# Attention kernel rewrite: engine schedules written out in line, loads spread over three issuing engines, first pair's weighted sum done in one group per half, names tidied

A Trainium2 kernel in raw Bass, reviewed for correctness before it was run.

## The reference

~~~python
import numpy as np
import jax
import jax.numpy as jnp
def _softmax(x, axis=-1):
    return jax.nn.softmax(x, axis=axis)
def _gelu(x):
    return jax.nn.gelu(x, approximate=True)
def _silu(x):
    return jax.nn.silu(x)
def _sigmoid(x):
    return jax.nn.sigmoid(x)
def _layernorm(x, axis=-1, eps=1e-05):
    m = jnp.mean(x, axis=axis, keepdims=True)
    v = jnp.var(x, axis=axis, keepdims=True)
    return (x - m) / jnp.sqrt(v + eps)
def _scatter_add(tgt, idx, src, axis=0):
    return tgt.at[idx].add(src)
def _segment_sum(src, seg, n):
    return jax.ops.segment_sum(src, seg, n)
kernel_name = 'mk_conv_seq_d1_conv_nchw256_r4_ba75cc'
def setup_inputs(seed: int=0):
    np.random.seed(seed)
    _w = jnp.asarray
    def _rec_inputs():
        import jax
        import jax.numpy as jnp
        _gk = jax.random.key(seed)
        x = -0.0002928 + 1 * jax.random.normal(jax.random.fold_in(_gk, 1), (4, 64, 16, 16), jnp.float32)
        return x
    x = _rec_inputs()
    def _L0_conv_setup():
        import jax, jax.numpy as jnp
        import numpy as np
        key = jax.random.key(seed)
        k1, k2, k3, k4 = jax.random.split(key, 4)
        b, c, h, w = (4, 64, 16, 16)
        dim_k = 64
        x = jax.random.normal(k1, (b, c, h, w), dtype=jnp.float32)
        limit = np.sqrt(6.0 / (dim_k + c)).astype(np.float32)
        W_q = jax.random.uniform(k2, (dim_k, c), minval=-limit, maxval=limit, dtype=jnp.float32)
        W_k = jax.random.uniform(k3, (dim_k, c), minval=-limit, maxval=limit, dtype=jnp.float32)
        W_v = jax.random.uniform(k4, (dim_k, c), minval=-limit, maxval=limit, dtype=jnp.float32)
        return {'x': x, 'W_q': W_q, 'W_k': W_k, 'W_v': W_v}
    _L0_conv_all = _L0_conv_setup()
    _L0_conv_in = {k: v for k, v in _L0_conv_all.items() if k in ('W_q', 'W_k', 'W_v')}
    del _L0_conv_all
    return {'x': x, 'L0_conv_W_q': _L0_conv_in['W_q'], 'L0_conv_W_k': _L0_conv_in['W_k'], 'L0_conv_W_v': _L0_conv_in['W_v']}
def reference(x, L0_conv_W_q, L0_conv_W_k, L0_conv_W_v):
    import jax
    import jax.numpy as jnp
    def _L0_conv_ref(x, W_q, W_k, W_v):
        import jax, jax.numpy as jnp
        import numpy as np
        b, c, h, w = x.shape
        dim_k = W_q.shape[0]
        xt = x.reshape(b, c, h * w)
        Q = jnp.einsum('kc,bcn->bnk', W_q, xt)
        K = jnp.einsum('kc,bcn->bkn', W_k, xt)
        V = jnp.einsum('kc,bcn->bnk', W_v, xt)
        scores = jnp.einsum('bnk,bkm->bnm', Q, K) / jnp.sqrt(jnp.float32(dim_k))
        A = jax.nn.softmax(scores, axis=2)
        out = jnp.einsum('bnm,bmk->bnk', A, V)
        out = out.transpose(0, 2, 1).reshape(b, dim_k, h, w)
        return x + out
    def _gn(v, G=32, eps=1e-05):
        B_, C_, H_, W_ = v.shape
        g = v.reshape(B_, G, C_ // G, H_, W_)
        m = jnp.mean(g, axis=(2, 3, 4), keepdims=True)
        s = jnp.var(g, axis=(2, 3, 4), keepdims=True)
        return ((g - m) / jnp.sqrt(s + eps)).reshape(v.shape)
    def _ln_c(v, eps=1e-06):
        m = jnp.mean(v, axis=1, keepdims=True)
        s = jnp.var(v, axis=1, keepdims=True)
        return (v - m) / jnp.sqrt(s + eps)
    def _ln_t(v, eps=1e-05):
        m = jnp.mean(v, axis=-1, keepdims=True)
        s = jnp.var(v, axis=-1, keepdims=True)
        return (v - m) / jnp.sqrt(s + eps)
    def _to_tokens(v):
        B_, C_, H_, W_ = v.shape
        return v.reshape(B_, C_, H_ * W_).transpose(0, 2, 1)
    def _from_tokens(t, like):
        B_, C_, H_, W_ = like.shape
        return t.transpose(0, 2, 1).reshape(B_, C_, H_, W_)
    x = _L0_conv_ref(x, L0_conv_W_q, L0_conv_W_k, L0_conv_W_v)
    return x
_drawn_inputs = setup_inputs
def setup_inputs(seed=0):
    import zlib
    import numpy as np
    out = dict(_drawn_inputs(seed))
    spreads = {}
    factors = {}
    for name, (base, spread) in spreads.items():
        noise = np.random.default_rng([zlib.crc32(name.encode()), seed]).standard_normal(out[name].shape)
        drawn = base * np.exp(spread * noise) if base else spread * noise
        out[name] = jnp.asarray(drawn.astype(out[name].dtype))
    for name, factor in factors.items():
        out[name] = (out[name] * factor).astype(out[name].dtype)
    return out
~~~

## The kernel before

This version passed the check below.

~~~python
from contextlib import ExitStack
import concourse.bass as bass
from concourse import mybir
F32 = mybir.dt.float32
ALU = mybir.AluOpType
ACT = mybir.ActivationFunctionType
AX = mybir.AxisListType
P = 128
C = 64
D = 64
B = 4
N = 256
PAIRS = B // 2
CHUNKS = N // P
WARM = 24
BUSY2 = 2
ACT_ORDER = [("m", 1), ("z", 1), ("e", 0), ("e", 1), ("e", 2), ("e", 3), ("e", 4), ("e", 5), ("e", 6), ("e", 7), ("t", 0), ("t", 2), ("t", 4), ("t", 6)]
DVE_ORDER = [("m", 0), ("z", 0), ("l", 0), ("l", 1), ("l", 2), ("i", 0), ("l", 3), ("i", 1), ("l", 4), ("i", 2), ("l", 5), ("i", 3), ("l", 6), ("i", 4), ("l", 7), ("i", 5),
             ("v",), ("i", 6), ("t", 1), ("i", 7), ("t", 3),  ("t", 5), ("y", 0, 0, 2), ("t", 7), ("y", 1, 0, 1), ("y", 1, 1, 2)]
PE_ORDER = [("z", 0), ("z", 1), ("s", 0), ("s", 1), ("s", 2), ("s", 3), ("s", 4), ("v", 0,0), ("s", 5), ("v", 0,1), ("s", 6), ("v", 1,0), ("s", 7),("v",1,1), ("i",),  ("t", 0),
            ("t", 1), ("t", 2), ("t", 3), ("t", 4), ("o", 0, 0), ("t", 5),("o", 0, 1),  ("t", 6), ("o", 1, 0),  ("t", 7), ("o", 1, 1)]
def attention_program(nc: bass.Bass, x: bass.AP, w_qqk: bass.AP, w_v2: bass.AP, out: bass.AP):
    with ExitStack() as ctx:
        def sb(name, shape):
            return ctx.enter_context(nc.sbuf_tensor(name, shape, F32))
        def bank(name):
            return ctx.enter_context(nc.psum_tensor(name, [P, 512], F32))
        def sem(name):
            return ctx.enter_context(nc.semaphore(name))
        x_sb = sb("x_sb", [P, PAIRS, N])
        qqk_sb = sb("qqk_sb", [D, 4 * C])
        wv2_sb = sb("wv2_sb", [P, P])
        m2_sb = sb("m2_sb", [P, P])
        z_sb = sb("z_sb", [P, PAIRS, N])
        v_sb = sb("v_sb", [P, PAIRS, CHUNKS, P])
        ident = sb("ident", [P, P])
        low = sb("low", [P, B * CHUNKS])
        total = sb("total", [P, B * CHUNKS])
        inverse = sb("inverse", [P, B * CHUNKS])
        e_sb = sb("e_sb", [P, B * CHUNKS, N])
        a_sb = sb("a_sb", [P, B * CHUNKS, N])
        at_sb = sb("at_sb", [P, PAIRS, 2, CHUNKS, N])
        y_sb = sb("y_sb", [P, PAIRS, N])
        scratch = sb("scratch", [P, 1])
        banks = [bank(f"bank{i}") for i in range(8)]
        s_ps = banks[0:4]
        z_ps = banks[4:6]
        v_ps, m_ps = banks[6], banks[7]
        at_ps = [banks[4], banks[5], banks[7], banks[6]]
        o_ps = {(0, 0): banks[0][:, 0:P], (0, 1): banks[0][:, P:2 * P],
                (1, 0): banks[1][:, 0:P], (1, 1): banks[2][:, 0:P]}
        tiles = [(p, c, h) for p in range(PAIRS) for c in range(CHUNKS) for h in range(2)]
        qqk_in = sem("qqk_in")
        wv_in = sem("wv_in")
        x_in = [sem(f"x_in{p}") for p in range(PAIRS)]
        m2_zeroed = sem("m2_zeroed")
        ident_zeroed = sem("ident_zeroed")
        ident_ready = sem("ident_ready")
        m_ready = sem("m_ready")
        m2_ready = [sem(f"m2_ready{h}") for h in range(2)]
        z_ready = sem("z_ready")
        z_copied = [sem(f"z_copied{p}") for p in range(PAIRS)]
        v_ready = sem("v_ready")
        v_copied = sem("v_copied")
        scores_ready = sem("scores_ready")
        low_ready = sem("low_ready")
        exp_ready = sem("exp_ready")
        inverse_ready = sem("inverse_ready")
        softmax_ready = sem("softmax_ready")
        transposed = sem("transposed")
        at_copied = [sem(f"at_copied{t}") for t in range(len(tiles))]
        o_ready = sem("o_ready")
        y_ready = sem("y_ready")
        stored = sem("stored")
        x_pairs = x.rearrange("(p r) n -> p r n", p=PAIRS)
        out_pairs = out.rearrange("(p r) n -> p r n", p=PAIRS)
        idle_operand = nc.const_aps.tensor(1.0, [P, P], mybir.dt.bfloat16)
        block = ctx.enter_context(nc.Block())
        @block.sync
        def _(sp):
            sp.dma_start(qqk_sb[:], w_qqk).then_inc(qqk_in, 16)
            sp.dma_start(x_sb[:, 0, :], x_pairs[0]).then_inc(x_in[0], 16)
            sp.dma_start(x_sb[:, 1, :], x_pairs[1]).then_inc(x_in[1], 16)
            sp.dma_start(wv2_sb[:], w_v2).then_inc(wv_in, 16)
            sp.wait_ge(y_ready, 1)
            sp.dma_start(out_pairs[0], y_sb[:, 0, :]).then_inc(stored, 16)
            for c in range(CHUNKS):
                sp.wait_ge(y_ready, 2 + c)
                cols = slice(c * P, (c + 1) * P)
                sp.dma_start(out_pairs[1][:, cols], y_sb[:, 1, cols]).then_inc(stored, 16)
            sp.wait_ge(stored, 16 * 3)
        @block.gpsimd
        def _(pool):
            nc.gpsimd.memset(m2_sb[:], 0.0).then_inc(m2_zeroed, 1)
            nc.gpsimd.memset(ident[:], 0.0).then_inc(ident_zeroed, 1)
            pool.wait_ge(ident_zeroed, 1)
            nc.gpsimd.affine_select(out=ident[:], in_=ident[:], compare_op=ALU.not_equal, fill=1.0,
                                    base=0, pattern=[[-1, P]], channel_multiplier=1).then_inc(ident_ready, 1)
            for t in range(len(tiles)):
                pool.wait_ge(inverse_ready, t + 1)
                nc.gpsimd.tensor_scalar(a_sb[:, t, :], e_sb[:, t, :], inverse[:, t:t + 1], 1.0,
                                        ALU.mult, ALU.mult).then_inc(softmax_ready, 1)
        def at_tile(t):
            p, c, h = tiles[t]
            return at_sb[:, p, h, :, c * P:(c + 1) * P]
        @block.scalar
        def _(act):
            nc.scalar.activation(scratch[:], nc.const_aps.tensor(1.0, [P, 1], F32), ACT.Exp)
            def negate_scale(h):
                act.wait_ge(m2_zeroed, 1)
                act.wait_ge(m_ready, 1)
                rows = slice(h * C, (h + 1) * C)
                nc.scalar.mul(m2_sb[rows, rows], m_ps[rows, h * C:(h + 1) * C], -float(D) ** -0.5).then_inc(m2_ready[h], 1)
            def copy_left(p):
                act.wait_ge(z_ready, p + 1)
                nc.scalar.copy(z_sb[:, p, :], z_ps[p][:, 0:N]).then_inc(z_copied[p], 1)
            def copy_values():
                act.wait_ge(v_ready, 4)
                nc.scalar.copy(v_sb[:].rearrange("p a c k -> p (a c k)"), v_ps[:]).then_inc(v_copied, 1)
            def exponentials(t):
                act.wait_ge(low_ready, t + 1)
                nc.scalar.activation(e_sb[:, t, :], s_ps[t % 4][:, 0:N], ACT.Exp, bias=low[:, t:t + 1], scale=-1.0,
                                     accum_out=total[:, t:t + 1]).then_inc(exp_ready, 1)
            def copy_transposed(t):
                act.wait_ge(transposed, t + 1)
                nc.scalar.copy(at_tile(t), at_ps[t % 4][:, 0:N].rearrange("p (k n) -> p k n", k=CHUNKS)
                               ).then_inc(at_copied[t], 1)
            for step, *args in ACT_ORDER:
                {"e": exponentials, "v": copy_values, "t": copy_transposed, "m": negate_scale, "z": copy_left}[step](*args)
        @block.vector
        def _(dve):
            def negate_scale(h):
                dve.wait_ge(m2_zeroed, 1)
                dve.wait_ge(m_ready, 1)
                rows = slice(h * C, (h + 1) * C)
                nc.vector.tensor_scalar(m2_sb[rows, rows], m_ps[rows, h * C:(h + 1) * C], -float(D) ** -0.5, None,
                                        ALU.mult).then_inc(m2_ready[h], 1)
            def copy_left(p):
                dve.wait_ge(z_ready, p + 1)
                nc.vector.tensor_copy(z_sb[:, p, :], z_ps[p][:, 0:N]).then_inc(z_copied[p], 1)
            def least(t):
                dve.wait_ge(scores_ready, t + 1)
                nc.vector.tensor_reduce(low[:, t:t + 1], s_ps[t % 4][:, 0:N], AX.X, ALU.min).then_inc(low_ready, 1)
            def invert(t):
                dve.wait_ge(exp_ready, t + 1)
                nc.vector.reciprocal(inverse[:, t:t + 1], total[:, t:t + 1]).then_inc(inverse_ready, 1)
            def copy_values():
                dve.wait_ge(v_ready, 4)
                nc.vector.tensor_copy(v_sb[:].rearrange("p a c k -> p (a c k)"), v_ps[:]).then_inc(v_copied, 1)
            def copy_transposed(t):
                dve.wait_ge(transposed, t + 1)
                nc.vector.tensor_copy(at_tile(t), at_ps[t % 4][:, 0:N].rearrange("p (k n) -> p k n", k=CHUNKS)
                                      ).then_inc(at_copied[t], 1)
            def add_input(p, c0, c1):
                cols = slice(c0 * P, c1 * P)
                dve.wait_ge(o_ready, 2 * p + c1)
                nc.vector.tensor_tensor(y_sb[:, p, cols], (banks[0][:, 0:N] if p == 0 else o_ps[p, c0]),
                                        x_sb[:, p, cols], ALU.add).then_inc(y_ready, 1)
            for step, *args in DVE_ORDER:
                {"l": least, "i": invert, "v": copy_values, "t": copy_transposed, "y": add_input, "m": negate_scale, "z": copy_left}[step](*args)
        @block.tensor
        def _(pe):
            def keep_busy(count):
                for _ in range(count):
                    nc.tensor.matmul(s_ps[0][:, 0:P], idle_operand, idle_operand, start=True, stop=True)
            keep_busy(WARM)
            pe.wait_ge(qqk_in, 16)
            nc.tensor.matmul(m_ps[:, 0:P], qqk_sb[:, 0:2 * C], qqk_sb[:, 2 * C:4 * C],
                             start=True, stop=True).then_inc(m_ready, 1)
            def values(p, c):
                pe.wait_ge(x_in[p], 16)
                pe.wait_ge(wv_in, 16)
                at = (p * CHUNKS + c) * P
                nc.tensor.matmul(v_ps[:, at:at + P], x_sb[:, p, c * P:(c + 1) * P], wv2_sb[:],
                                 start=True, stop=True).then_inc(v_ready, 1)
            def left_side(p):
                pe.wait_ge(x_in[p], 16)
                nc.tensor.matmul(z_ps[p][:, 0:N], m2_sb[:], x_sb[:, p, :], start=True, stop=True).then_inc(z_ready, 1)
            def scores(t):
                p, c, h = tiles[t]
                pe.wait_ge(z_copied[p], 1)
                if t >= 4:
                    pe.wait_ge(exp_ready, t - 3)
                rows = slice(h * C, (h + 1) * C)
                nc.tensor.matmul(s_ps[t % 4][:, 0:N], z_sb[rows, p, c * P:(c + 1) * P], x_sb[rows, p, :],
                                 start=True, stop=True).then_inc(scores_ready, 1)
            def transpose(t):
                if t < 2:
                    pe.wait_ge(z_copied[t], 1)
                elif t == 2:
                    pe.wait_ge(m2_ready[0], 1)
                    pe.wait_ge(m2_ready[1], 1)
                elif t == 3:
                    pe.wait_ge(v_copied, 1)
                else:
                    pe.wait_ge(at_copied[t - 4], 1)
                pe.wait_ge(softmax_ready, t + 1)
                for k in range(CHUNKS):
                    mm = nc.tensor.transpose(at_ps[t % 4][:, k * P:(k + 1) * P], a_sb[:, t, k * P:(k + 1) * P], ident[:])
                mm.then_inc(transposed, 1)
            def weighted_values(p, c):
                if p == 0 and c == 0:
                    pe.wait_ge(v_copied, 1)
                    pe.wait_ge(exp_ready, 5)
                if p == 1:
                    pe.wait_ge(exp_ready, 6 + c)
                for h in range(2):
                    pe.wait_ge(at_copied[4 * p + 2 * c + h], 1)
                for k in range(CHUNKS):
                    for h in range(2):
                        mm = nc.tensor.matmul(o_ps[p, c][h * D:(h + 1) * D, :], v_sb[:, p, k, h * D:(h + 1) * D],
                                              at_sb[:, p, h, k, c * P:(c + 1) * P], start=(k == 0), stop=(k == CHUNKS - 1))
                mm.then_inc(o_ready, 1)
            keep_busy(BUSY2)
            pe.wait_ge(m2_ready[0], 1)
            pe.wait_ge(m2_ready[1], 1)
            for step, *args in PE_ORDER:
                {"z": left_side, "s": scores, "v": values, "t": transpose, "o": weighted_values, "b": keep_busy,
                 "i": lambda: pe.wait_ge(ident_ready, 1)}[step](*args)
def kernel(x, L0_conv_W_q, L0_conv_W_k, L0_conv_W_v):
    import numpy as np
    import concourse.bacc as bacc
    from concourse.bass_utils import run_bass_kernel_spmd
    shape = x.shape
    w_q, w_k, w_v = (np.asarray(w) for w in (L0_conv_W_q, L0_conv_W_k, L0_conv_W_v))
    w_v2 = np.zeros((P, P), np.float32)
    w_v2[0:C, 0:D] = w_v.T
    w_v2[C:P, D:P] = w_v.T
    arrays = {
        "x_dram": np.ascontiguousarray(np.asarray(x).reshape(B * C, N)),
        "w_qqk_dram": np.ascontiguousarray(np.concatenate([w_q, w_q, w_k, w_k], axis=1)),
        "w_v2_dram": w_v2,
    }
    nc = bacc.Bacc("TRN2", target_bir_lowering=False, num_devices=1)
    ins = [nc.dram_tensor(name, a.shape, F32, kind="ExternalInput").ap() for name, a in arrays.items()]
    out = nc.dram_tensor("out_dram", (B * D, N), F32, kind="ExternalOutput").ap()
    attention_program(nc, *ins, out)
    result = run_bass_kernel_spmd(nc, [arrays], core_ids=[0])
    return result.results[0]["out_dram"].reshape(shape)
~~~

## The change

The rewrite replaces the table-driven step orders with explicit per-engine sequences, so the schedule can be read where it runs. The four input loads are now issued from SP, ScalarE and GpSimd instead of all from SP. Three of the four value products move ahead of the score products, and the transposed-tile copies are rebalanced between ScalarE and VectorE. The first pair's weighted values become one accumulation group per half, 256 columns wide, and the mathematics is otherwise unchanged.

~~~diff
--- before.py
+++ after.py
@@ -1,64 +1,63 @@
 from contextlib import ExitStack
 import concourse.bass as bass
 from concourse import mybir
 F32 = mybir.dt.float32
+BF16 = mybir.dt.bfloat16
 ALU = mybir.AluOpType
 ACT = mybir.ActivationFunctionType
 AX = mybir.AxisListType
 P = 128
 C = 64
 D = 64
 B = 4
 N = 256
-PAIRS = B // 2
+BANK = 512
+HALVES = 2
+PAIRS = B // HALVES
 CHUNKS = N // P
-WARM = 24
-BUSY2 = 2
-ACT_ORDER = [("m", 1), ("z", 1), ("e", 0), ("e", 1), ("e", 2), ("e", 3), ("e", 4), ("e", 5), ("e", 6), ("e", 7), ("t", 0), ("t", 2), ("t", 4), ("t", 6)]
-DVE_ORDER = [("m", 0), ("z", 0), ("l", 0), ("l", 1), ("l", 2), ("i", 0), ("l", 3), ("i", 1), ("l", 4), ("i", 2), ("l", 5), ("i", 3), ("l", 6), ("i", 4), ("l", 7), ("i", 5),
-             ("v",), ("i", 6), ("t", 1), ("i", 7), ("t", 3),  ("t", 5), ("y", 0, 0, 2), ("t", 7), ("y", 1, 0, 1), ("y", 1, 1, 2)]
-PE_ORDER = [("z", 0), ("z", 1), ("s", 0), ("s", 1), ("s", 2), ("s", 3), ("s", 4), ("v", 0,0), ("s", 5), ("v", 0,1), ("s", 6), ("v", 1,0), ("s", 7),("v",1,1), ("i",),  ("t", 0),
-            ("t", 1), ("t", 2), ("t", 3), ("t", 4), ("o", 0, 0), ("t", 5),("o", 0, 1),  ("t", 6), ("o", 1, 0),  ("t", 7), ("o", 1, 1)]
-def attention_program(nc: bass.Bass, x: bass.AP, w_qqk: bass.AP, w_v2: bass.AP, out: bass.AP):
+TILES = [(p, c, h) for p in range(PAIRS) for c in range(CHUNKS) for h in range(HALVES)]
+PAIR_TILES = CHUNKS * HALVES
+T = len(TILES)
+WARM_LOADS = 24
+WARM_PRODUCT = 2
+def attention_program(nc: bass.Bass, x: bass.AP, w_qk: bass.AP, w_v2: bass.AP, out: bass.AP):
     with ExitStack() as ctx:
         def sb(name, shape):
             return ctx.enter_context(nc.sbuf_tensor(name, shape, F32))
-        def bank(name):
-            return ctx.enter_context(nc.psum_tensor(name, [P, 512], F32))
         def sem(name):
             return ctx.enter_context(nc.semaphore(name))
         x_sb = sb("x_sb", [P, PAIRS, N])
-        qqk_sb = sb("qqk_sb", [D, 4 * C])
+        qk_sb = sb("qk_sb", [D, 4 * C])
         wv2_sb = sb("wv2_sb", [P, P])
         m2_sb = sb("m2_sb", [P, P])
         z_sb = sb("z_sb", [P, PAIRS, N])
         v_sb = sb("v_sb", [P, PAIRS, CHUNKS, P])
         ident = sb("ident", [P, P])
-        low = sb("low", [P, B * CHUNKS])
-        total = sb("total", [P, B * CHUNKS])
-        inverse = sb("inverse", [P, B * CHUNKS])
-        e_sb = sb("e_sb", [P, B * CHUNKS, N])
-        a_sb = sb("a_sb", [P, B * CHUNKS, N])
-        at_sb = sb("at_sb", [P, PAIRS, 2, CHUNKS, N])
+        low = sb("low", [P, T])
+        total = sb("total", [P, T])
+        inverse = sb("inverse", [P, T])
+        e_sb = sb("e_sb", [P, T, N])
+        a_sb = sb("a_sb", [P, T, N])
+        at_sb = sb("at_sb", [P, PAIRS, HALVES, CHUNKS, N])
         y_sb = sb("y_sb", [P, PAIRS, N])
-        scratch = sb("scratch", [P, 1])
-        banks = [bank(f"bank{i}") for i in range(8)]
-        s_ps = banks[0:4]
-        z_ps = banks[4:6]
-        v_ps, m_ps = banks[6], banks[7]
-        at_ps = [banks[4], banks[5], banks[7], banks[6]]
-        o_ps = {(0, 0): banks[0][:, 0:P], (0, 1): banks[0][:, P:2 * P],
-                (1, 0): banks[1][:, 0:P], (1, 1): banks[2][:, 0:P]}
-        tiles = [(p, c, h) for p in range(PAIRS) for c in range(CHUNKS) for h in range(2)]
-        qqk_in = sem("qqk_in")
+        table_out = sb("table_out", [P, 1])
+        ones = nc.const_aps.tensor(1.0, [P, P], BF16)
+        banks = [ctx.enter_context(nc.psum_tensor(f"bank{i}", [P, BANK], F32)) for i in range(8)]
+        s_ps = [banks[t % 4][:, 0:N] for t in range(T)]
+        z_ps = [banks[4][:, 0:N], banks[5][:, 0:N]]
+        m_ps = banks[7][:, 0:P]
+        v_ps = banks[6][:]
+        at_ps = [banks[(4, 5, 7, 6)[t % 4]][:, 0:N] for t in range(T)]
+        o_ps = {(0, 0): banks[0][:, 0:N], (1, 0): banks[1][:, 0:P], (1, 1): banks[2][:, 0:P]}
+        qk_in = sem("qk_in")
         wv_in = sem("wv_in")
         x_in = [sem(f"x_in{p}") for p in range(PAIRS)]
         m2_zeroed = sem("m2_zeroed")
         ident_zeroed = sem("ident_zeroed")
         ident_ready = sem("ident_ready")
         m_ready = sem("m_ready")
-        m2_ready = [sem(f"m2_ready{h}") for h in range(2)]
+        m2_copied = [sem(f"m2_copied{h}") for h in range(HALVES)]
         z_ready = sem("z_ready")
         z_copied = [sem(f"z_copied{p}") for p in range(PAIRS)]
         v_ready = sem("v_ready")
         v_copied = sem("v_copied")
@@ -67,157 +66,182 @@
         exp_ready = sem("exp_ready")
         inverse_ready = sem("inverse_ready")
         softmax_ready = sem("softmax_ready")
         transposed = sem("transposed")
-        at_copied = [sem(f"at_copied{t}") for t in range(len(tiles))]
+        at_copied = [sem(f"at_copied{t}") for t in range(T)]
         o_ready = sem("o_ready")
         y_ready = sem("y_ready")
         stored = sem("stored")
         x_pairs = x.rearrange("(p r) n -> p r n", p=PAIRS)
         out_pairs = out.rearrange("(p r) n -> p r n", p=PAIRS)
-        idle_operand = nc.const_aps.tensor(1.0, [P, P], mybir.dt.bfloat16)
+        def half(h):
+            return slice(h * C, (h + 1) * C)
+        def chunk(c):
+            return slice(c * P, (c + 1) * P)
+        def transposed_in_sbuf(t):
+            p, c, h = TILES[t]
+            return at_sb[:, p, h, :, chunk(c)]
+        def transposed_in_psum(t):
+            return at_ps[t].rearrange("r (k n) -> r k n", k=CHUNKS)
         block = ctx.enter_context(nc.Block())
         @block.sync
         def _(sp):
-            sp.dma_start(qqk_sb[:], w_qqk).then_inc(qqk_in, 16)
-            sp.dma_start(x_sb[:, 0, :], x_pairs[0]).then_inc(x_in[0], 16)
+            sp.dma_start(qk_sb[:], w_qk).then_inc(qk_in, 16)
             sp.dma_start(x_sb[:, 1, :], x_pairs[1]).then_inc(x_in[1], 16)
-            sp.dma_start(wv2_sb[:], w_v2).then_inc(wv_in, 16)
             sp.wait_ge(y_ready, 1)
             sp.dma_start(out_pairs[0], y_sb[:, 0, :]).then_inc(stored, 16)
             for c in range(CHUNKS):
                 sp.wait_ge(y_ready, 2 + c)
-                cols = slice(c * P, (c + 1) * P)
-                sp.dma_start(out_pairs[1][:, cols], y_sb[:, 1, cols]).then_inc(stored, 16)
-            sp.wait_ge(stored, 16 * 3)
+                sp.dma_start(out_pairs[1][:, chunk(c)], y_sb[:, 1, chunk(c)]).then_inc(stored, 16)
+            sp.wait_ge(stored, 16 * (1 + CHUNKS))
         @block.gpsimd
         def _(pool):
+            pool.dma_start(wv2_sb[:], w_v2).then_inc(wv_in, 16)
             nc.gpsimd.memset(m2_sb[:], 0.0).then_inc(m2_zeroed, 1)
             nc.gpsimd.memset(ident[:], 0.0).then_inc(ident_zeroed, 1)
             pool.wait_ge(ident_zeroed, 1)
             nc.gpsimd.affine_select(out=ident[:], in_=ident[:], compare_op=ALU.not_equal, fill=1.0,
                                     base=0, pattern=[[-1, P]], channel_multiplier=1).then_inc(ident_ready, 1)
-            for t in range(len(tiles)):
+            for t in range(T):
                 pool.wait_ge(inverse_ready, t + 1)
                 nc.gpsimd.tensor_scalar(a_sb[:, t, :], e_sb[:, t, :], inverse[:, t:t + 1], 1.0,
                                         ALU.mult, ALU.mult).then_inc(softmax_ready, 1)
-        def at_tile(t):
-            p, c, h = tiles[t]
-            return at_sb[:, p, h, :, c * P:(c + 1) * P]
         @block.scalar
         def _(act):
-            nc.scalar.activation(scratch[:], nc.const_aps.tensor(1.0, [P, 1], F32), ACT.Exp)
-            def negate_scale(h):
-                act.wait_ge(m2_zeroed, 1)
-                act.wait_ge(m_ready, 1)
-                rows = slice(h * C, (h + 1) * C)
-                nc.scalar.mul(m2_sb[rows, rows], m_ps[rows, h * C:(h + 1) * C], -float(D) ** -0.5).then_inc(m2_ready[h], 1)
-            def copy_left(p):
-                act.wait_ge(z_ready, p + 1)
-                nc.scalar.copy(z_sb[:, p, :], z_ps[p][:, 0:N]).then_inc(z_copied[p], 1)
-            def copy_values():
-                act.wait_ge(v_ready, 4)
-                nc.scalar.copy(v_sb[:].rearrange("p a c k -> p (a c k)"), v_ps[:]).then_inc(v_copied, 1)
             def exponentials(t):
                 act.wait_ge(low_ready, t + 1)
-                nc.scalar.activation(e_sb[:, t, :], s_ps[t % 4][:, 0:N], ACT.Exp, bias=low[:, t:t + 1], scale=-1.0,
+                nc.scalar.activation(e_sb[:, t, :], s_ps[t], ACT.Exp, bias=low[:, t:t + 1], scale=-1.0,
                                      accum_out=total[:, t:t + 1]).then_inc(exp_ready, 1)
             def copy_transposed(t):
                 act.wait_ge(transposed, t + 1)
-                nc.scalar.copy(at_tile(t), at_ps[t % 4][:, 0:N].rearrange("p (k n) -> p k n", k=CHUNKS)
-                               ).then_inc(at_copied[t], 1)
-            for step, *args in ACT_ORDER:
-                {"e": exponentials, "v": copy_values, "t": copy_transposed, "m": negate_scale, "z": copy_left}[step](*args)
+                nc.scalar.copy(transposed_in_sbuf(t), transposed_in_psum(t)).then_inc(at_copied[t], 1)
+            act.dma_start(x_sb[:, 0, :], x_pairs[0]).then_inc(x_in[0], 16)
+            nc.scalar.activation(table_out[:], ones[:, 0:1], ACT.Exp)
+            act.wait_ge(m2_zeroed, 1)
+            act.wait_ge(m_ready, 1)
+            nc.scalar.mul(m2_sb[half(0), half(0)], m_ps[half(0), half(0)], -float(D) ** -0.5).then_inc(m2_copied[0], 1)
+            act.wait_ge(z_ready, 1)
+            nc.scalar.copy(z_sb[:, 0, :], z_ps[0]).then_inc(z_copied[0], 1)
+            for t in range(0, 6):
+                exponentials(t)
+            for t in (0, 2, 1):
+                copy_transposed(t)
+            for t in (6, 7):
+                exponentials(t)
+            for t in (4, 6):
+                copy_transposed(t)
         @block.vector
         def _(dve):
-            def negate_scale(h):
-                dve.wait_ge(m2_zeroed, 1)
-                dve.wait_ge(m_ready, 1)
-                rows = slice(h * C, (h + 1) * C)
-                nc.vector.tensor_scalar(m2_sb[rows, rows], m_ps[rows, h * C:(h + 1) * C], -float(D) ** -0.5, None,
-                                        ALU.mult).then_inc(m2_ready[h], 1)
-            def copy_left(p):
-                dve.wait_ge(z_ready, p + 1)
-                nc.vector.tensor_copy(z_sb[:, p, :], z_ps[p][:, 0:N]).then_inc(z_copied[p], 1)
             def least(t):
                 dve.wait_ge(scores_ready, t + 1)
-                nc.vector.tensor_reduce(low[:, t:t + 1], s_ps[t % 4][:, 0:N], AX.X, ALU.min).then_inc(low_ready, 1)
+                nc.vector.tensor_reduce(low[:, t:t + 1], s_ps[t], AX.X, ALU.min).then_inc(low_ready, 1)
             def invert(t):
                 dve.wait_ge(exp_ready, t + 1)
                 nc.vector.reciprocal(inverse[:, t:t + 1], total[:, t:t + 1]).then_inc(inverse_ready, 1)
-            def copy_values():
-                dve.wait_ge(v_ready, 4)
-                nc.vector.tensor_copy(v_sb[:].rearrange("p a c k -> p (a c k)"), v_ps[:]).then_inc(v_copied, 1)
             def copy_transposed(t):
                 dve.wait_ge(transposed, t + 1)
-                nc.vector.tensor_copy(at_tile(t), at_ps[t % 4][:, 0:N].rearrange("p (k n) -> p k n", k=CHUNKS)
-                                      ).then_inc(at_copied[t], 1)
-            def add_input(p, c0, c1):
-                cols = slice(c0 * P, c1 * P)
-                dve.wait_ge(o_ready, 2 * p + c1)
-                nc.vector.tensor_tensor(y_sb[:, p, cols], (banks[0][:, 0:N] if p == 0 else o_ps[p, c0]),
-                                        x_sb[:, p, cols], ALU.add).then_inc(y_ready, 1)
-            for step, *args in DVE_ORDER:
-                {"l": least, "i": invert, "v": copy_values, "t": copy_transposed, "y": add_input, "m": negate_scale, "z": copy_left}[step](*args)
+                nc.vector.tensor_copy(transposed_in_sbuf(t), transposed_in_psum(t)).then_inc(at_copied[t], 1)
+            def add_input(part, p, cols, weighted):
+                dve.wait_ge(o_ready, part + 1)
+                nc.vector.tensor_tensor(y_sb[:, p, cols], weighted, x_sb[:, p, cols], ALU.add).then_inc(y_ready, 1)
+            dve.wait_ge(m2_zeroed, 1)
+            dve.wait_ge(m_ready, 1)
+            nc.vector.tensor_scalar(m2_sb[half(1), half(1)], m_ps[half(1), half(1)], -float(D) ** -0.5, None,
+                                    ALU.mult).then_inc(m2_copied[1], 1)
+            dve.wait_ge(z_ready, 2)
+            nc.vector.tensor_copy(z_sb[:, 1, :], z_ps[1]).then_inc(z_copied[1], 1)
+            least(0)
+            least(1)
+            for t in range(4):
+                least(t + 2)
+                invert(t)
+            invert(4)
+            dve.wait_ge(v_ready, PAIRS * CHUNKS)
+            nc.vector.tensor_copy(v_sb[:].rearrange("r p c k -> r (p c k)"), v_ps).then_inc(v_copied, 1)
+            invert(5)
+            least(6)
+            least(7)
+            copy_transposed(3)
+            invert(6)
+            invert(7)
+            copy_transposed(5)
+            add_input(0, 0, slice(0, N), o_ps[0, 0])
+            copy_transposed(7)
+            add_input(1, 1, chunk(0), o_ps[1, 0])
+            add_input(2, 1, chunk(1), o_ps[1, 1])
         @block.tensor
         def _(pe):
-            def keep_busy(count):
+            def idle_matmuls(count):
                 for _ in range(count):
-                    nc.tensor.matmul(s_ps[0][:, 0:P], idle_operand, idle_operand, start=True, stop=True)
-            keep_busy(WARM)
-            pe.wait_ge(qqk_in, 16)
-            nc.tensor.matmul(m_ps[:, 0:P], qqk_sb[:, 0:2 * C], qqk_sb[:, 2 * C:4 * C],
-                             start=True, stop=True).then_inc(m_ready, 1)
+                    nc.tensor.matmul(s_ps[0][:, 0:P], ones, ones, start=True, stop=True)
             def values(p, c):
                 pe.wait_ge(x_in[p], 16)
                 pe.wait_ge(wv_in, 16)
-                at = (p * CHUNKS + c) * P
-                nc.tensor.matmul(v_ps[:, at:at + P], x_sb[:, p, c * P:(c + 1) * P], wv2_sb[:],
+                nc.tensor.matmul(v_ps[:, chunk(p * CHUNKS + c)], x_sb[:, p, chunk(c)], wv2_sb[:],
                                  start=True, stop=True).then_inc(v_ready, 1)
             def left_side(p):
                 pe.wait_ge(x_in[p], 16)
-                nc.tensor.matmul(z_ps[p][:, 0:N], m2_sb[:], x_sb[:, p, :], start=True, stop=True).then_inc(z_ready, 1)
+                for h in range(HALVES):
+                    pe.wait_ge(m2_copied[h], 1)
+                nc.tensor.matmul(z_ps[p], m2_sb[:], x_sb[:, p, :], start=True, stop=True).then_inc(z_ready, 1)
             def scores(t):
-                p, c, h = tiles[t]
+                p, c, h = TILES[t]
                 pe.wait_ge(z_copied[p], 1)
                 if t >= 4:
                     pe.wait_ge(exp_ready, t - 3)
-                rows = slice(h * C, (h + 1) * C)
-                nc.tensor.matmul(s_ps[t % 4][:, 0:N], z_sb[rows, p, c * P:(c + 1) * P], x_sb[rows, p, :],
+                nc.tensor.matmul(s_ps[t], z_sb[half(h), p, chunk(c)], x_sb[half(h), p, :],
                                  start=True, stop=True).then_inc(scores_ready, 1)
             def transpose(t):
-                if t < 2:
+                if t in (0, 1):
                     pe.wait_ge(z_copied[t], 1)
                 elif t == 2:
-                    pe.wait_ge(m2_ready[0], 1)
-                    pe.wait_ge(m2_ready[1], 1)
+                    for h in range(HALVES):
+                        pe.wait_ge(m2_copied[h], 1)
                 elif t == 3:
                     pe.wait_ge(v_copied, 1)
                 else:
                     pe.wait_ge(at_copied[t - 4], 1)
                 pe.wait_ge(softmax_ready, t + 1)
                 for k in range(CHUNKS):
-                    mm = nc.tensor.transpose(at_ps[t % 4][:, k * P:(k + 1) * P], a_sb[:, t, k * P:(k + 1) * P], ident[:])
-                mm.then_inc(transposed, 1)
-            def weighted_values(p, c):
-                if p == 0 and c == 0:
-                    pe.wait_ge(v_copied, 1)
-                    pe.wait_ge(exp_ready, 5)
-                if p == 1:
-                    pe.wait_ge(exp_ready, 6 + c)
-                for h in range(2):
-                    pe.wait_ge(at_copied[4 * p + 2 * c + h], 1)
+                    last = nc.tensor.transpose(at_ps[t][:, chunk(k)], a_sb[:, t, chunk(k)], ident[:])
+                last.then_inc(transposed, 1)
+            def weighted_values(p, cols, weighted):
                 for k in range(CHUNKS):
-                    for h in range(2):
-                        mm = nc.tensor.matmul(o_ps[p, c][h * D:(h + 1) * D, :], v_sb[:, p, k, h * D:(h + 1) * D],
-                                              at_sb[:, p, h, k, c * P:(c + 1) * P], start=(k == 0), stop=(k == CHUNKS - 1))
-                mm.then_inc(o_ready, 1)
-            keep_busy(BUSY2)
-            pe.wait_ge(m2_ready[0], 1)
-            pe.wait_ge(m2_ready[1], 1)
-            for step, *args in PE_ORDER:
-                {"z": left_side, "s": scores, "v": values, "t": transpose, "o": weighted_values, "b": keep_busy,
-                 "i": lambda: pe.wait_ge(ident_ready, 1)}[step](*args)
+                    for h in range(HALVES):
+                        last = nc.tensor.matmul(weighted[half(h), :], v_sb[:, p, k, half(h)], at_sb[:, p, h, k, cols],
+                                                start=(k == 0), stop=(k == CHUNKS - 1))
+                last.then_inc(o_ready, 1)
+            idle_matmuls(WARM_LOADS)
+            pe.wait_ge(qk_in, 16)
+            nc.tensor.matmul(m_ps, qk_sb[:, 0:2 * C], qk_sb[:, 2 * C:4 * C], start=True, stop=True).then_inc(m_ready, 1)
+            idle_matmuls(WARM_PRODUCT)
+            values(0, 0)
+            values(0, 1)
+            left_side(0)
+            values(1, 0)
+            left_side(1)
+            for t in range(0, 6):
+                scores(t)
+            values(1, 1)
+            scores(6)
+            pe.wait_ge(ident_ready, 1)
+            for t in (0, 1, 2):
+                transpose(t)
+            scores(7)
+            for t in (3, 4, 5):
+                transpose(t)
+            pe.wait_ge(v_copied, 1)
+            pe.wait_ge(exp_ready, 5)
+            for t in range(PAIR_TILES):
+                pe.wait_ge(at_copied[t], 1)
+            weighted_values(0, slice(0, N), o_ps[0, 0])
+            transpose(6)
+            transpose(7)
+            for c in range(CHUNKS):
+                pe.wait_ge(exp_ready, 6 + c)
+                for h in range(HALVES):
+                    pe.wait_ge(at_copied[PAIR_TILES + c * HALVES + h], 1)
+                weighted_values(1, chunk(c), o_ps[1, c])
 def kernel(x, L0_conv_W_q, L0_conv_W_k, L0_conv_W_v):
     import numpy as np
     import concourse.bacc as bacc
     from concourse.bass_utils import run_bass_kernel_spmd
@@ -227,9 +251,9 @@
     w_v2[0:C, 0:D] = w_v.T
     w_v2[C:P, D:P] = w_v.T
     arrays = {
         "x_dram": np.ascontiguousarray(np.asarray(x).reshape(B * C, N)),
-        "w_qqk_dram": np.ascontiguousarray(np.concatenate([w_q, w_q, w_k, w_k], axis=1)),
+        "w_qk_dram": np.ascontiguousarray(np.concatenate([w_q, w_q, w_k, w_k], axis=1)),
         "w_v2_dram": w_v2,
     }
     nc = bacc.Bacc("TRN2", target_bir_lowering=False, num_devices=1)
     ins = [nc.dram_tensor(name, a.shape, F32, kind="ExternalInput").ap() for name, a in arrays.items()]
~~~

## The check

The check is the build for the chip, then a run in the instruction-level simulator with its race detector on. The run must end, and the outputs must be finite and agree with the reference within bounds. The ways it can end:

A. it passes
B. a data race: two accesses to the same memory (SBUF, PSUM or DRAM) that nothing orders, a PSUM bank conflict among them
C. a semaphore race: a wait that different increments can meet, or an increment or clear that is not ordered with a wait and can change what the wait sees
D. deadlock or hang: instructions wait on each other for ever, whether the build finds the cycle, the simulator stops, or the run times out
E. NaN or inf turns up in an output or on the way
F. wrong values: finite, but they differ from the reference by more than the check allows
G. a read of memory that was never written or still holds another tile's data, or an access out of bounds
H. the build refuses the kernel: no space, an operand or instruction that the hardware rules do not allow, or a check of the builder such as low-precision accumulation
I. the chip stops the program with an error

## The review, before the run

PSUM reuse is the largest risk, because all eight banks are reused. Each bank was followed in PE program order.

- **Bank 0** holds the idle matmuls, scores 0 and 4, then `o_ps[0, 0]`. Score 4 waits for `exp_ready` 1. The weighted sum waits for `exp_ready` 5, which means exponential 4 has finished, and the minimum before it too through `low_ready`.
- **Banks 1 and 2** receive `o_ps[1, c]` after `pe.wait_ge(exp_ready, 6 + c)`. That covers exponentials 5 and 6, the last readers there. Scores 5, 6 and 7 wait for `exp_ready` 2, 3 and 4.
- **Banks 4 and 5** go from z to tiles 0/4 and 1/5. Transposes 0 and 1 wait for `z_copied[t]`; transposes 4 and 5 wait for `at_copied[t - 4]`.
- **Bank 7** goes from the weight product to tiles 2/6. Transpose 2 waits for both `m2_copied` and transpose 6 for `at_copied[2]`. ScalarE and VectorE read this bank together, but on partitions 0-63 and 64-127. The Trainium skill's PSUM page counts collisions per bank and quadrant, so these do not meet.
- **Bank 6** goes from values to tiles 3/7. VectorE copies it only at `v_ready` 4, transpose 3 waits for `v_copied`, and transpose 7 for `at_copied[3]`.

Deadlock is the next risk, since every order changed.

- PE runs scores 0-5, values(1,1), score 6, transposes 0-2, score 7, transposes 3-5, the first weighted sum, transposes 6-7.
- Score 7 sits behind transpose 2, which needs `softmax_ready` 3 and so `invert(2)`. VectorE does that long before it blocks in `least(7)`.
- ScalarE's copies 0, 2, 1 need `transposed` at 3 at most. PE reaches 3 without any of those copies, because transposes 0-2 wait only on `z_copied` and `m2_copied`.
- Exponential 7 needs `least(7)`, hence score 7, which itself waits for `z_copied[1]` and `exp_ready` 4.
- Transpose 3 needs `v_copied`. VectorE copies values after `invert(4)`, and values(1,1) was issued before score 6.
- VectorE's `copy_transposed(5)` precedes its first add, and PE issues transpose 5 before that weighted sum. VectorE's `invert(6)` and `invert(7)` come before the add, so transposes 6 and 7 can proceed.

No cycle remains.

Semaphore counts match. `scores_ready`, `low_ready`, `exp_ready`, `inverse_ready`, `softmax_ready` and `transposed` each have one producing engine that works through tiles 0 to 7 in order. Copies out of numerical order use separate `at_copied[t]` semaphores, so 0, 2, 1 confuses nothing. `o_ready` reaches 1, 2, 3, matching `part + 1`; `y_ready` does the same for SP. Each load has its own semaphore with a full 16. The stores share `stored`, but the only wait is for the total, 48.

SBUF ordering holds.

- `m2_sb` is zeroed before either block is written, and PE waits for both blocks.
- VectorE reads `x_sb` without waiting on `x_in`, but `o_ready` follows PE's own wait.
- GpSimd reads `e_sb` through `inverse_ready`, which follows `exp_ready`.
- `e_sb`, `a_sb`, `at_sb`, `low`, `total` and `inverse` have separate slots per tile.

The wider weighted sum reads `at_sb[:, 0, h, k, 0:256]`. It needs both column chunks and both halves, which are tiles 0-3, and `for t in range(PAIR_TILES)` waits for exactly those. The two halves start groups in different quadrants, so `start=(k == 0)` for half 1 does not clear half 0. The output is 256 fp32 columns, half a bank.

Operands and numerics: `ones[:, 0:1]` feeds bf16 to the table-warming Exp, a legal input whose output nobody reads. The SWDGE load is fp32 to fp32. The negated scale, minimum, exponential and reciprocal are unchanged, and the `half(h)` slices select the diagonal blocks used before.

The least trusted place is PE's stretch from score 6 to the first weighted sum, where three engines' new orders interlock. Every wait there resolves to an earlier instruction.

Chances: A 93%, B 2%, C 1%, D 1%, E 0.5%, F 0.5%, G 0.5%, H 1%, I 0.5%.

Forecast: A.

## The result

The version passed the check.

## Why

The check passed, and each risky place in the new order is closed by a wait or by the order in which an engine issues its instructions. No run with a wait removed is shown, so every slip below is worked out from the code and marked not run.

**PE order against VectorE order.** VectorE has `least(7)` in front of `copy_transposed(3)`. PE has `scores(7)` in front of the first weighted sum, which waits for `at_copied[t]` of tiles 0 to 3. So `least(7)` is fed before PE needs tile 3's copy.
- With `scores(7)` behind that sum, PE would wait for the copy while VectorE waited in `least(7)`: a hang (not run).
- Transpose 2 stands before `scores(7)` and needs `softmax_ready` 3, hence `invert(2)`, which VectorE issues well before `least(7)`.
- `copy_transposed(6)` follows `exponentials(6)` on ScalarE. In front of it, the copy would need the softmax of a tile whose exponential is queued behind it (not run).

**Score banks.** Tiles t and t + 4 share a bank. `pe.wait_ge(exp_ready, t - 3)` makes score 4 wait for exponential 0, which itself waited for minimum 0. A count one lower would let score 4 overwrite bank 0 under its readers (not run).

**Transpose banks.** Three waits carry weight.
- `pe.wait_ge(v_copied, 1)` at tile 3 is needed: `softmax_ready` 4 reaches back only to `invert(3)`, and the values copy follows `invert(4)`.
- `pe.wait_ge(at_copied[t - 4], 1)` is needed for tile 4: its softmax reaches back to exponential 4, while copy 0 follows exponential 5 on ScalarE.
- Copies run 0, 2, 1 on ScalarE, and one semaphore per tile keeps that safe. A single counter would show 2 after copies 0 and 2, and tile 5 could start early (not run).

**Output banks.** `pe.wait_ge(exp_ready, 5)` and `pe.wait_ge(exp_ready, 6 + c)` guard banks 0, 1 and 2. They are also implied. Transpose 5, ahead of the first sum, waited for `softmax_ready` 6, which goes through `inverse_ready` 6 to `exp_ready` 6. Transposes 6 and 7 do the same for the second pair. These lines are a second guard.

**The wider sum.** It reads 256 columns of `at_sb`, filled by tiles 0 to 3, and `for t in range(PAIR_TILES)` covers all four. Waiting for only tiles 0 and 1, as a 128-column sum did, would leave VectorE's copy of tile 3 unordered (not run). The two halves start groups on partitions 0-63 and 64-127, so neither start clears the other's quadrants. The result fills half a bank.

**Counts.** `o_ready` now has three increments where it had four. `dve.wait_ge(o_ready, part + 1)` asks for 1, 2 and 3. The old formula `2 * p + c1` would have asked the last add for 4 and hung (not run). `y_ready` asks for 1, 2 and 3, and `stored` for 48 from three stores. Every load has its own semaphore.

**Bank 7.** ScalarE reads its block on partitions 0-63 and VectorE its block on 64-127. Both wait for `m_ready`, and no quadrant is shared.

The evidence does not show whether any redundant wait could be dropped, nor whether the new schedule is faster.

## On a chip

A simulator pass says nothing here about speed. The table-driven `Exp` is not exact: the Trainium skill's "ScalarE: Activation LUTs" page reports measured errors up to 165 ULP. The concurrent reads of bank 7 lie in different quadrants, which the skill's PSUM page reports as clean when measured on trn2. No chip run of this kernel is shown.

## The review in hindsight

The forecast was right. The deciding step was the walk through PE's new order: "Score 7 sits behind transpose 2, which needs `softmax_ready` 3 and so `invert(2)`", together with the check that copies 0, 2, 1 need at most three transposes. Those close the possible cycles around score 7 and around ScalarE's early copies; the review's other deadlock lines cover exponential 7, the values copy and the first add. The recount of `o_ready` and the check that the 256-column sum needs tiles 0 to 3 closed the two places where the new grouping changed a number.

One small slip: the review says that transposes 0-2 wait "only on `z_copied` and `m2_copied`", but each also waits for `softmax_ready` at `t + 1`. That wait resolves too, since exponentials 0 to 2 precede the copies on ScalarE and `invert(0)` to `invert(2)` precede `least(7)` on VectorE.

One small gap: the review rests the reuse of banks 0, 1 and 2 on the `exp_ready` waits alone. The `softmax_ready` waits in transposes 5, 6 and 7 already imply them, so those banks were safer than the review showed. Neither affected the outcome.

## What to carry to other kernels

When a kernel's per-engine orders are rewritten, list for each engine what stands in front of each waiting instruction, and follow each wait back to a producer that does not queue behind the waiter. When two accumulation groups are merged into one, recount the semaphore it raises, recompute every wait value, and widen the operand waits to all the tiles the wider read covers. When several engines complete tiles out of numerical order, check that no wait takes a shared count for a particular tile; a separate semaphore per tile, as here, keeps that safe.
